# A change to a kernel

A Trainium2 kernel in raw Bass for eight cores. Each change is traced through the code before it is run; then its result is given, and at the end why.

## The inputs

From the reference program:

~~~python
kernel_name = 'mk_seq_preln_d1_jaxref_1024_9df861'
~~~

The reference program's inputs, by name, type and shape, before any split over the cores:

~~~text
L0_attn_x: float32 [4, 4096, 1024]
L0_attn_W_qkv: float32 [3072, 1024]
L0_attn_conv_w: float32 [3072, 1, 4]
L0_attn_W_z: float32 [1024, 1024]
L0_attn_W_b: float32 [16, 1024]
L0_attn_W_a: float32 [16, 1024]
L0_attn_dt_bias: float32 [16]
L0_attn_A_log: float32 [16]
L0_attn_W_out: float32 [1024, 1024]
L0_ffn_G1_R: float32 [1, 32, 4, 32]
L0_ffn_G2_R: float32 [4, 16, 1, 16]
L0_ffn_G1_I: float32 [1, 32, 4, 32]
L0_ffn_G2_I: float32 [4, 16, 1, 16]
L0_ffn_bias_real: float32 [512]
L0_ffn_bias_imag: float32 [512]
~~~

## The kernel

This version passes the check below. Parts that the changes do not touch are left out, as marked.

~~~python
import numpy as np
import contextlib
import concourse.bass as bass
import concourse.mybir as mybir
F32 = mybir.dt.float32
BF16 = mybir.dt.bfloat16
AF = mybir.ActivationFunctionType
ALU = mybir.AluOpType
H, HD, D, CDIM = 16, 64, 1024, 3072
# ... lines 10 to 17 stand in the diff
    W_qkv, conv_w, W_z = f("L0_attn_W_qkv"), f("L0_attn_conv_w"), f("L0_attn_W_z")
    W_b, W_a, W_out = f("L0_attn_W_b"), f("L0_attn_W_a"), f("L0_attn_W_out")
    dtb, alog = f("L0_attn_dt_bias"), f("L0_attn_A_log")
    br, bi = f("L0_ffn_bias_real"), f("L0_ffn_bias_imag")
    wall = np.concatenate([W_qkv, W_z], 0)
    wcat = np.ascontiguousarray(
        wall.reshape(32, 128, 8, 128).transpose(0, 3, 2, 1).reshape(32, 128, 1024))
    wout = np.ascontiguousarray(
        W_out.T.reshape(8, 128, 1024).transpose(1, 0, 2).reshape(128, 8192))
    wab = np.ascontiguousarray(
        np.concatenate([W_a, W_b], 0).reshape(32, 8, 128).transpose(2, 1, 0).reshape(128, 256))
    cw = np.ascontiguousarray(
        conv_w[:, 0, :].reshape(24, 128, 4).transpose(1, 0, 2).reshape(128, 96))
    p = np.arange(128)
    r = p % 32
    isa = (r < 16).astype(np.float32)
    hh = r % 16
    prow = np.zeros((128, 6), np.float32)
    prow[:, 0] = np.where(isa > 0, 1.0, -1.0)
    prow[:, 1] = np.where(isa > 0, dtb[hh], 0.0)
    prow[:, 2] = np.where(isa > 0, alog[hh], 0.0)
    prow[:, 3] = np.where(isa > 0, -1.0, 1.0)
    prow[:, 4] = isa
    prow[:, 5] = np.where(isa > 0, 0.0, -0.5)
    sel = np.zeros((128, 128), np.float32)
    mask32 = np.zeros((128, 32), np.float32)
    for q in range(128):
        if r[q] < 16:
# ... lines 46 to 59 stand in the diff
        return np.repeat(g, 16, axis=1).transpose(1, 0, 2, 3).reshape(128, 512)
    def t2(G2):
        g = np.transpose(G2[:, :, 0, :], (2, 0, 1)).reshape(16, 64)
        return np.tile(g, (8, 1))
# ... lines 64 to 76 stand in the diff
    common = {k: np.ascontiguousarray(v, dtype=np.float32) for k, v in common.items()}
    in_maps = []
    for core in range(8):
        b, half = core // 2, core % 2
        m = dict(common)
        m["x"] = np.ascontiguousarray(x[b])
        m["half"] = np.array([[half]], np.int32)
# ... lines 84 to 91 stand in the diff
    def mark(self, ins):
        ins.then_inc(self.h, 1)
        self.v += 1
        return (self, self.v)
    def need(self, *toks):
        for tok in toks:
# ... lines 98 to 111 stand in the diff
        return (self, self.v)
    def gotr(self, lane, out, in_):
        lane.e.dma_start_transpose(out=out, in_=in_).then_inc(self.h, 16)
        self.v += 16
        return (self, self.v)
    @property
    def tok(self):
        return (self, self.v)
def build_program():
    nc = bass.Bass("TRN2", target_bir_lowering=False)
    es = contextlib.ExitStack()
    def din(name, shape):
        return nc.dram_tensor(name, list(shape), F32, kind="ExternalInput").ap()
    def dint(name, shape, dt):
        return nc.dram_tensor(name, list(shape), dt, kind="Internal").ap()
    d_x = din("x", [8 * TT, D])
    d_half = nc.dram_tensor("half", [1, 1], mybir.dt.int32, kind="ExternalInput").ap()
    d_w = din("wcat", [32, 128, 1024])
    d_wout = din("woutd", [128, 8192])
    d_wab = din("wab", [128, 256])
    d_cw = din("cw", [128, 96])
# ... lines 133 to 146 stand in the diff
    wscr = dint("wscr", [32, 128, 1024], BF16)
# ... lines 148 to 161 stand in the diff
    zT = sb("s_zT", [128, 8, TT])
    ksq = [sb(f"s_ksq{i}", [128, TT]) for i in range(NK)]
    qsq = sb("s_qsq", [128, 8, 128])
    eb = sb("s_eb", [128, 8, TT])
    xa = [sb(f"s_xa{i}", [128, D], F32) for i in range(2)]
    x2 = [sb(f"s_x2{i}", [128, D], F32) for i in range(3)]
    lnx = [sb(f"s_lnx{i}", [128, D]) for i in range(2)]
    ln2 = sb("s_ln2", [128, D])
    ln2T = [sb(f"s_ln2T{i}", [128, 8, 128]) for i in range(2)]
    vtok = sb("s_vtok", [128, 1024])
    ktil = sb("s_ktil", [128, 1024])
    dsb = sb("s_dsb", [128, 2048])
    o2 = dsb[:, 0:1024]
    og = sb("s_og", [128, 1024])
    gated = sb("s_gated", [128, 1024])
    rb = sb("s_rb", [128, 8, 128], F32)
    S_f = sb("s_S", [128, 512], F32)
    S_b = sb("s_Sb", [128, 512])
    ind51 = sb("s_ind51", [51, 2048])
    b3 = [sb(f"s_b3{i}", [51, TT]) for i in range(2)]
    ga = sb("s_ga", [128, 128], F32)
    gA = sb("s_gA", [128, 128], F32)
    gt = sb("s_gt", [128, 128], F32)
    gEK = ga
    gEA = sb("s_gEA", [128, 128])
    a3 = sb("s_a3", [128, 3, 128])
    ekT = [sb(f"s_ekT{i}", [128, 128], F32) for i in range(2)]
# ... lines 189 to 197 stand in the diff
    cw = sb("s_cw", [128, 24, 4], F32)
# ... lines 199 to 213 stand in the diff
    facc = x2[1][:, 512:1024]
    ftmp = x2[2][:, 0:512]
    pR = [es.enter_context(nc.psum_tensor(f"pR{i}", [128, 512], F32))[:] for i in range(3)]
    pG = es.enter_context(nc.psum_tensor("pG", [128, 512], F32))[:]
    pA = es.enter_context(nc.psum_tensor("pA", [128, 1024], F32))[:]
    pB = es.enter_context(nc.psum_tensor("pB", [128, 1024], F32))[:]
    pAb = pA.bitcast(BF16)
    sems = {}
    def sem(name):
        if name not in sems:
# ... lines 224 to 237 stand in the diff
        q_tr, q_tr2 = slots("qtr", 2), slots("qtq", 2)
        q_y = slots("qy", 3)
        q_c = slots("qc", 21)
        q_a, q_e = slots("qa", 1)[0], slots("qe", 4)
        q_b3 = slots("qb", 3)
        q_i = slots("qi", 1)[0]
# ... lines 244 to 250 stand in the diff
        def xrow(m):
            return d_x[m * 128:(m + 1) * 128, :]
        def xbuf(m):
            return x2[m - 2] if m in (2, 3) else xa[m % 2]
        xa_tok, norm_tok = {}, {}
        def x_load(m):
            if m >= 4 * NT or m in xa_tok:
                return
# ... lines 259 to 270 stand in the diff
        for val, col in ((1e-5, 0), (1.0, 1), (1e-6, 2), (6.4e-11, 3)):
# ... lines 272 to 278 stand in the diff
        G.need(t_mem)
        def cc_order(u):
            if u < NPRE:
                return list(range(8, 24))
            return list(range(8, 24)) + list(range(0, 8)) + list(range(24, 32))
        w_uses = [(u, cc) for u in range(NT) for cc in cc_order(u)]
        d_uses = [(u, cc) for (u, cc) in w_uses if cc < 24]
        w_pos = {k: i for i, k in enumerate(w_uses)}
        d_pos = {k: i for i, k in enumerate(d_uses)}
        def w_issue(i):
            if i >= len(w_uses):
                return
            u, cc = w_uses[i]
            sl = i % NW
            prev = proj_tok.get(w_uses[i - NW]) if i >= NW else None
            if cc in wscr_tok:
                Y.need(prev, q_ws[sl].tok, wscr_tok[cc])
                w_tok[i] = q_w[sl].go(Y, wr[sl], wscr[cc])
            else:
                G.need(prev, q_ws[sl].tok)
                w_tok[i] = q_wc[sl].go(G, wr[sl], d_w[cc])
                wscr_tok[cc] = None
# ... lines 301 to 305 left out
        def d_issue(i):
# ... lines 307 to 309 left out
            sl = i % ND
# ... lines 311 to 337 left out
        def rstd(bn, tok):
# ... lines 339 to 341 left out
            return S.mark(S.e.activation(out=bn[:, 15:16], in_=bn[:, 14:15], func=AF.Exp,
                                         scale=-0.5))
# ... lines 344 to 347 left out
        def ln1_norm(m):
            if m >= 4 * NT:
                return
            u, c = m // 4, m % 4
            bn = bnA[m % 2]
            V.need(rs_tok[m], tr_tok.get(m - 2))
            norm_tok[m] = V.mark(V.e.tensor_scalar(
                out=lnx[m % 2], in0=xbuf(m), scalar1=bn[:, 12:13], scalar2=bn[:, 15:16],
                op0=ALU.subtract, op1=ALU.mult))
            Y.need(norm_tok[m], stream_done.get(u - 2))
            tr_tok[m] = q_tr[m % 2].gotr(Y, lnxT[u % 2][:, :, c * 128:(c + 1) * 128], lnx[m % 2])
            x_load(m + 4 if m < 2 else m + 2)
        ring_free = [None, None, None]
        ring_i = [0]
        def ring():
            i = ring_i[0] % 3
# ... lines 364 to 372 stand in the diff
        lhalo_tok = [None]
        ksq_i = [0]
        pend_k2 = []
        gate_read = [None]
        def proj_mm(u, cc):
            i = w_pos[(u, cc)]
            P.need(w_tok[i], *[tr_tok[4 * u + c] for c in range(4)])
            k, ps = ring()
            w = wr[i % NW]
            for dc in range(8):
                ins = P.e.matmul(ps, w[:, dc * 128:(dc + 1) * 128], lnxT[u % 2][:, dc, :],
# ... lines 384 to 455 stand in the diff
            proj_tok[(u, cc)] = t
            w_keep(i)
            w_issue(i + NW)
            S.need(t, og_tok.get(4 * (u - 1 - NPRE) + 3))
            z_tok[(u, cc)] = ring_free[k] = S.mark(S.e.activation(
                out=zT[:, cc - 24, :], in_=ps, func=AF.Silu))
# ... lines 462 to 465 left out
        def gates_a(u):
            P.need(*[tr_tok[4 * u + c] for c in range(4)])
            P.need(t_wab, gate_free[0])
            for dc in range(8):
                for c in range(4):
                    ins = P.e.matmul(pG[32 * c:32 * c + 32, 0:128], wab[:, dc, :],
# ... lines 472 to 474 left out
        def gates_b(u):
            S.need(gtok["ab"], t_prow, gtok.get("At"))
            t = S.mark(S.e.activation(out=ga, in_=pG[:, 0:128], func=AF.Exp,
                                      scale=prow[:, 0:1], bias=prow[:, 1:2]))
# ... lines 479 to 518 left out
            gtok["bias"] = V.mark(V.e.tensor_tensor(out=gcol[:, 0:1], in0=gA[:, 127:128],
                                                    in1=prow[:, 4:5], op=ALU.mult))
        def gates_d(u):
            S.need(gtok["bias"], gtok.get("tr"))
            t_ek = S.mark(S.e.activation(out=gEK, in_=gA, func=AF.Exp, scale=prow[:, 3:4],
                                         bias=gcol[:, 0:1]))
# ... lines 525 to 549 left out
        ek_tok, ek_done = {}, {}
        eb_tok = {}
        def eb_load(u):
# ... lines 553 to 557 left out
            for par in range(2):
                src = escr[u - NPRE].rearrange("h c t -> h (c t)")[par:16:2, :]
# ... lines 560 to 567 left out
        exp_tok = {}
        U_tok, S_tok, Sb_tok, Sg_tok = {}, {}, {}, {}
        ss_tok, ssb_tok, r_tok, o2_tok = {}, {}, {}, {}
        gat_tok, out_tok, x2_tok, x2ld_tok, y_tok, yst_tok = {}, {}, {}, {}, {}, {}
        qt_tok, qsq_tok = {}, {}
        norm2_tok, l2_tok, l2st_tok, l2rs_tok, ffn_tok = {}, {}, {}, {}, {}
# ... lines 574 to 580 left out
        def tvk(g):
            t, c = g // 4, g % 4
            P.need(*psA_free[0])
            P.need(t_i128b, silu_tok[(t, 23)], silu_tok[(t, 15)])
            po = post[t % 2]
            for j in range(8):
                ins = P.e.transpose(out=pAb[:, j * 128:(j + 1) * 128],
                                    in_=po[:, 16 + j, c * 128:(c + 1) * 128], identity=i128b)
            t1_ = P.mark(ins)
            for j in range(8):
                ins = P.e.transpose(out=pAb[:, 1024 + j * 128:1024 + (j + 1) * 128],
                                    in_=po[:, 8 + j, c * 128:(c + 1) * 128], identity=i128b)
            t2_ = P.mark(ins)
            e = ekT[t % 2]
            V.need(t1_, ek_tok[t], U_tok.get(g - 1))
            tv[g] = V.mark(V.e.tensor_tensor(
                out=vtok.rearrange("p (h w) -> p h w", w=64),
                in0=pAb[:, 0:1024].rearrange("p (h w) -> p h w", w=64),
                in1=e[:, 32 * c + 16:32 * c + 32, None].broadcast_to([128, 16, 64]), op=ALU.mult))
            V.need(t2_)
            tk[g] = V.mark(V.e.tensor_tensor(
                out=ktil.rearrange("p (h w) -> p h w", w=64),
                in0=pAb[:, 1024:2048].rearrange("p (h w) -> p h w", w=64),
                in1=e[:, 32 * c:32 * c + 16, None].broadcast_to([128, 16, 64]), op=ALU.mult))
            psA_free[0] = [tk[g]]
            if c == 3:
                ek_done[t] = (tk[g],)
        def decay(n, h2):
            t, c = NPRE + n // 4, n % 4
# ... lines 610 to 629 stand in the diff
            P.need(*fr[0])
            po = post[t % 2]
            sl = slice(c * 128, (c + 1) * 128)
            P.need(silu_tok[(t, 7)])
            for ql in range(4):
                cc = h2 * 4 + ql
                for par in range(2):
                    rows = slice(par * 64, par * 64 + 64)
                    ins = P.e.matmul(ps[:, par * 512 + ql * 128:par * 512 + (ql + 1) * 128],
                                     po[rows, 8 + cc, sl], po[rows, cc, sl],
                                     start=True, stop=True, tile_position=(par * 64, 0))
            tok = P.mark(ins)
            V.need(tok, exp_tok[(n, h2)])
            dd = dsb[:, h2 * 1024:(h2 + 1) * 1024]
            (P0_tok, P1_tok)[h2][n] = V.mark(V.e.tensor_tensor(out=dd, in0=ps, in1=dd, op=ALU.mult))
            fr[0] = [V_last()]
        def V_last():
            return (V, V.v)
        def qtil(n):
            t, c = NPRE + n // 4, n % 4
            sl = slice(c * 128, (c + 1) * 128)
            V.need(*eb_tok[t])
            V.need(silu_tok[(t, 7)])
            qt_tok[n] = V.mark(V.e.tensor_tensor(out=eb[:, :, sl], in0=post[t % 2][:, 0:8, sl],
                                                 in1=eb[:, :, sl], op=ALU.mult))
            G.need(silu_tok[(t, 7)], ss_tok.get(n - 1))
            qsq_tok[n] = G.mark(G.e.tensor_tensor(out=qsq, in0=post[t % 2][:, 0:8, sl],
                                                  in1=post[t % 2][:, 0:8, sl], op=ALU.mult))
        def oT(n):
            t, c = NPRE + n // 4, n % 4
            g = 4 * t + c
            sl = slice(c * 128, (c + 1) * 128)
# ... lines 662 to 664 left out
            for hb in range(2):
                if hb == 1:
                    P.need(P1_tok[n])
                for h in range(8 * hb, 8 * hb + 8):
                    cc, par = h // 2, h % 2
# ... lines 670 to 673 left out
                for h in range(8 * hb, 8 * hb + 8):
                    cc, par = h // 2, h % 2
                    rows = slice(par * 64, par * 64 + 64)
                    ins = P.e.matmul(pB[rows, cc * 128:(cc + 1) * 128],
                                     S_b[rows, cc * 64:(cc + 1) * 64], eb[rows, cc, sl],
                                     start=False, stop=(h % 8 >= 6),
                                     tile_position=(par * 64, par * 64))
                halves.append(P.mark(ins))
            oT_tok[n] = halves[1]
            V.need(z_tok[(t, 31)], gat_tok.get(n - 1))
            for hb in range(2):
                hc = slice(hb * 512, hb * 512 + 512)
                S.need(halves[hb])
                o2_tok[n] = S.mark(S.e.activation(out=o2[:, hc], in_=pB[:, hc], func=AF.Square))
                V.need(o2_tok[n])
                og_tok[n] = V.mark(V.e.tensor_tensor(
                    out=og[:, hc].rearrange("p (a b) -> p a b", a=4),
                    in0=pB[:, hc].rearrange("p (a b) -> p a b", a=4),
                    in1=zT[:, 4 * hb:4 * hb + 4, sl], op=ALU.mult))
# ... lines 693 to 706 stand in the diff
                cc, par = h // 2, h % 2
                ins = P.e.matmul(pA[par * 64:par * 64 + 64, cc * 64:(cc + 1) * 64],
                                 ktil[:, h * 64:(h + 1) * 64], vtok[:, h * 64:(h + 1) * 64],
                                 start=(h < 2), stop=(h >= 14), tile_position=(0, par * 64))
            U_tok[g] = P.mark(ins)
            if c == 3 and t < NPRE:
# ... lines 713 to 731 stand in the diff
                G.need(S_tok[g], oT_tok.get(n))
                Sb_tok[g] = G.mark(G.e.tensor_copy(out=S_b, in_=S_f))
            if c == 3:
# ... lines 735 to 751 stand in the diff
                out=gated.rearrange("p (a b) -> p a b", a=8),
                in0=og.rearrange("p (a b) -> p a b", a=8), in1=rb, op=ALU.mult))
        def xr_load(n):
            if n >= 4 * NOWN:
                return
            Y.need(yst_tok.get(n - 3), ffnw[0])
            x2ld_tok[n] = q_x2[n % 3].go(Y, x2[n % 3], xrow(4 * NPRE + n))
        def outproj(n):
            P.need(*psB_free[0])
            P.need(gat_tok[n], late["wout"])
            for cc in range(8):
                for hf in range(2):
                    ins = P.e.matmul(pB[:, hf * 512:(hf + 1) * 512],
                                     gated[:, cc * 128:(cc + 1) * 128],
                                     wout[:, cc, hf * 512:(hf + 1) * 512],
# ... lines 767 to 769 left out
            x2_tok[n] = V.mark(V.e.tensor_tensor(out=x2[n % 3], in0=pB, in1=x2[n % 3], op=ALU.add))
            psB_free[0] = [x2_tok[n]]
        def ln2_stats(n):
            bn = bnB[n % 2]
            V.need(x2_tok[n], norm2_tok.get(n - 2))
            V.e.bn_stats(out=bn[:, 0:6], in_=x2[n % 3][:, 0:512])
            t = V.mark(V.e.bn_stats(out=bn[:, 6:12], in_=x2[n % 3][:, 512:1024]))
# ... lines 777 to 780 left out
        def ln2_norm(n):
            bn = bnB[n % 2]
            V.need(l2rs_tok[n], l2_tok.get(n - 1))
            t = norm2_tok[n] = V.mark(V.e.tensor_scalar(
                out=ln2, in0=x2[n % 3], scalar1=bn[:, 12:13], scalar2=bn[:, 15:16],
# ... lines 786 to 803 stand in the diff
            yst_tok[n] = q_y[n % 3].go(Y, y[n * 128:(n + 1) * 128, :], x2[n % 3])
        def unfold():
            toks = [cload(Y, ft1[0], d_t1[0]), cload(Y, ft1[1], d_t1[1]),
                    cload(Y, ft2[0], d_t2[0]), cload(Y, ft2[1], d_t2[1])]
            V.need(*toks)
            t = None
            for k in range(2):
                for rc in range(4):
                    a = ft1[k][:, rc * 128:(rc + 1) * 128]
                    for c in range(4):
                        V.need(t)
                        t = V.mark(V.e.tensor_tensor(
                            out=(facc if c == 0 else ftmp).rearrange("p (b e) -> p b e", b=32),
                            in0=a[:, c * 32:(c + 1) * 32, None].broadcast_to([128, 32, 16]),
                            in1=ft2[k][:, None, c * 16:(c + 1) * 16].broadcast_to([128, 32, 16]),
# ... lines 819 to 826 left out
                    if k == 0:
                        V.e.tensor_copy(out=wbig[:, rc, 0:512], in_=facc)
                        yield
                        t = V.mark(V.e.tensor_copy(out=wbig[:, 4 + rc, 512:1024], in_=facc))
                    else:
                        V.e.tensor_copy(out=wbig[:, rc, 512:1024], in_=facc)
                        yield
                        t = V.mark(V.e.tensor_scalar(out=wbig[:, 4 + rc, 0:512], in0=facc,
                                                     scalar1=-1.0, scalar2=None, op0=ALU.mult))
                    yield
            ffnw[0] = t
        unfolding = [None]
        def uf(k):
# ... lines 840 to 861 stand in the diff
        ln1_rstd(1)
        for m in range(4):
            ln1_norm(m)
            if m < 2:
                ln1_stats(m + 2)
                ln1_rstd(m + 2)
# ... lines 868 to 882 stand in the diff
                u = t + 1
                g = 4 * t + s
                own = NPRE <= t < NT
                att = 0 <= t < NT
                n = g - 4 * NPRE
# ... lines 888 to 890 left out
                streaming = u < NT
                if streaming:
                    E = E_own[s] if u >= NPRE else list(range(8 + 4 * s, 12 + 4 * s))
# ... lines 894 to 909 stand in the diff
                            zproj(u, Z.pop(0))
                            uf(RATE)
                n1, n2 = n - 1, n - 2
                on1 = 0 <= n1 < 4 * NOWN
                on2 = 0 <= n2 < 4 * NOWN
                ln1_rstd(m)
                if on2:
# ... lines 917 to 945 stand in the diff
                    i51_load(n + 1) if s < 3 or not streaming else None
                    xr_load(n)
                if own:
                    qk(n, 0)
                fc(1)
                if own:
# ... lines 952 to 955 left out
                if streaming and s == 2:
                    gates_e(u)
                if own:
                    oT(n)
                fc(1 if own else 8)
                fz(1)
                if att:
                    state(g)
                if streaming and s == 3:
                    eb_load(u)
                    if u >= NPRE:
                        i51_load(4 * (u - NPRE))
# ... lines 968 to 972 left out
                fc(8)
                fz(2)
# ... lines 975 to 981 stand in the diff
                    stream_done[u] = (P, P.v)
                ln1_stats(m + 1)
# ... lines 984 to 987 left out
                if t == max(NPRE - 3, -1) and s == 3:
                    late["wout"] = cload(G, wout.rearrange("p a b -> p (a b)"), d_wout)
                if t == NPRE - 2 and s == 3:
                    G.need(stream_done[NPRE - 1])
                    lhalo_tok[0] = G.mark(G.e.tensor_copy(
                        out=lhalo, in_=lnxT[(NPRE - 1) % 2][:, :, 508:512]))
        for q in (q_w + q_wc + q_ws + q_d + q_ds + q_xa + q_x2 + q_tr + q_tr2 + q_y + q_c + q_b3 + q_eb
                  + q_rb + q_e + [q_a, q_i, q_r]):
            if q.v > 0:
                Y.need(q.tok)
# ... lines 998 to 1003 stand in the diff
        emit(0, SPLIT)
    with nc.Else():
        emit(SPLIT, 8 - SPLIT)
# ... lines 1007 to 1009 left out
def kernel(**inputs):
    in_maps = host_prep(inputs)
    nc = build_program()
    res = run_bass_kernel_spmd(nc, in_maps, core_ids=list(range(8)))
    out = np.empty((4, 4096, 1024), np.float32)
    cut = SPLIT * TT
# ... lines 1016 to 1022 left out
~~~

## The check

Each version is built for the chip and then run in the instruction-level simulator with its race detector on. The run must end, and the outputs must be finite and agree with the reference within bounds. A version can fail by a data race, a semaphore race, a deadlock, NaN or inf, wrong values, a read of memory that it has not written, or a refusal by the build. The simulator fills memory that was never written with NaN and refuses most reads of bytes that still belong to an earlier tile.

## Change 1, to the kernel above

~~~diff
--- before.py
+++ after.py
@@ -10,8 +10,7 @@
 TT = 512
 SPLIT = 5
 NCH = 4
-MASKNEG = -57344.0
-NW, ND, NP, NK = 5, 6, 8, 3
+NW, ND, NP, NK = 5, 6, 7, 4
 def host_prep(inputs):
     f = lambda k: np.asarray(inputs[k], np.float32)
     x = f("L0_attn_x")
@@ -46,14 +45,12 @@
             par = r[q] % 2
             sel[q, par * 64:(par + 1) * 64] = 1.0
             mask32[q, (q // 32) * 8 + r[q] // 2] = 1.0
-    bones = np.zeros((128, 8, 16), np.float32)
+    bones = np.zeros((128, 8, 32), np.float32)
     bones32 = np.zeros((128, 8, 32), np.float32)
     for cc in range(8):
         for par in range(2):
-            bones[par * 64:(par + 1) * 64, cc, 2 * cc + par] = 1.0
+            bones[par * 64:(par + 1) * 64, cc, 16 * (cc % 2) + par] = 1.0
             bones32[par * 64:(par + 1) * 64, cc, 16 + 2 * cc + par] = 1.0
-    mneg = np.where(np.arange(128)[:, None] > np.arange(128)[None, :],
-                    np.float32(MASKNEG), np.float32(0.0))
     ind16 = -np.repeat(np.eye(16, dtype=np.float32), 128, axis=1)
     def t1(G1):
         g = np.transpose(G1[0], (2, 1, 0)).reshape(4, 8, 4, 32)
@@ -64,13 +61,12 @@
     common = dict(
         wcat=wcat, woutd=wout, wab=wab, cw=cw, prow=prow,
         sel=sel, mask32=mask32,
-        bones=bones.reshape(128, 128), bonesq=(bones * 0.004096).reshape(128, 128),
+        bones=bones.reshape(128, 256), bonesq=(bones * 0.004096).reshape(128, 256),
         bones32=bones32.reshape(128, 256),
         i128=np.eye(128, dtype=np.float32),
-        masknegT=np.ascontiguousarray(mneg.T),
         ind48=np.tile(ind16, (3, 1)),
         ones3=np.ones((3, 512), np.float32),
-        biasri=np.concatenate([br, bi]).reshape(2, 512),
+        biasri=np.concatenate([br, bi]).reshape(1, 1024),
         t1r=t1(f("L0_ffn_G1_R")), t2r=t2(f("L0_ffn_G2_R")),
         t1i=t1(f("L0_ffn_G1_I")), t2i=t2(f("L0_ffn_G2_I")),
     )
@@ -84,8 +80,9 @@
         in_maps.append(m)
     return in_maps
 class Lane:
-    def __init__(self, eng, sem):
+    def __init__(self, eng, name, sem):
         self.e = eng
+        self.name = name
         self.h = sem
         self.v = 0
         self.seen = {}
@@ -98,14 +95,15 @@
             if tok is None:
                 continue
             src, val = tok
-            if val <= 0 or self.seen.get(id(src), 0) >= val:
+            if val <= 0 or self.seen.get(src.name, 0) >= val:
                 continue
             self.e.wait_ge(src.h, val)
-            self.seen[id(src)] = val
+            self.seen[src.name] = val
 class Slot:
-    def __init__(self, sem):
+    def __init__(self, name, sem, begun):
+        self.name = name
         self.h = sem
-        self.v = 0
+        self.v = 16 * begun
     def go(self, lane, out, in_):
         lane.e.dma_start(out=out, in_=in_).then_inc(self.h, 16)
         self.v += 16
@@ -133,14 +131,13 @@
     d_prow = din("prow", [128, 6])
     d_sel = din("sel", [128, 128])
     d_mask32 = din("mask32", [128, 32])
-    d_bones = din("bones", [128, 128])
-    d_bonesq = din("bonesq", [128, 128])
+    d_bones = din("bones", [128, 256])
+    d_bonesq = din("bonesq", [128, 256])
     d_bones32 = din("bones32", [128, 256])
     d_i128 = din("i128", [128, 128])
-    d_mneg = din("masknegT", [128, 128])
     d_ind48 = din("ind48", [48, 2048])
     d_ones3 = din("ones3", [3, 512])
-    d_bias = din("biasri", [2, 512])
+    d_bias = din("biasri", [1, 1024])
     d_t1 = [din("t1r", [128, 512]), din("t1i", [128, 512])]
     d_t2 = [din("t2r", [128, 64]), din("t2i", [128, 64])]
     y = nc.dram_tensor("y", [SPLIT * TT, D], F32, kind="ExternalOutput").ap()
@@ -148,14 +145,14 @@
     dscr = dint("dscr", [24, 128, 512], BF16)
     ascr = dint("ascr", [SPLIT, 4, 32, 3, 128], BF16)
     escr = dint("escr", [SPLIT, 16, 4, 128], BF16)
-    rscr = dint("rscr", [SPLIT * NCH, 16, 128], F32)
+    rscr = dint("rscr", [SPLIT * NCH, 128, 128], F32)
     sb = lambda name, shape, dt=BF16: es.enter_context(nc.sbuf_tensor(name, shape, dt))[:]
     wout = sb("s_wout", [128, 8, 1024])
     wbig = sb("s_wbig", [128, 8, 1024])
     wr = [sb(f"s_w{i}", [128, 1024]) for i in range(NW)]
     dr = [sb(f"s_d{i}", [128, 512]) for i in range(ND)]
     lnxT = [sb(f"s_lnxT{i}", [128, 8, TT]) for i in range(2)]
-    pre = [sb(f"s_pre{i}", [128, 516]) for i in range(NP)]
+    pre = sb("s_pre", [128, NP, 516])
     halo = sb("s_halo", [128, 24, 4])
     lhalo = sb("s_lhalo", [128, 8, 4])
     post = [sb(f"s_post{i}", [128, 24, TT]) for i in range(2)]
@@ -189,9 +186,8 @@
     gam = [sb(f"s_gam{i}", [128, 32], F32) for i in range(2)]
     gcol = sb("s_gcol", [128, 2], F32)
     rhs32 = sb("s_rhs32", [128, 32], F32)
-    ssb = sb("s_ssb", [16, 128], F32)
-    lnr = sb("s_lnr", [16, 128], F32)
-    r32 = sb("s_r32", [16, 128], F32)
+    ssb = sb("s_ssb", [128, 128], F32)
+    r32 = sb("s_r32", [128, 128], F32)
     bnA = [sb(f"s_bnA{i}", [128, 16], F32) for i in range(2)]
     bnB = [sb(f"s_bnB{i}", [128, 16], F32) for i in range(2)]
     wab = sb("s_wab", [128, 8, 32])
@@ -199,15 +195,12 @@
     prow = sb("s_prow", [128, 8], F32)
     sel = sb("s_sel", [128, 128], F32)
     mask32 = sb("s_mask32", [128, 32], F32)
-    bones = sb("s_bones", [128, 8, 16])
-    bonesq = sb("s_bonesq", [128, 8, 16])
+    bones = sb("s_bones", [128, 8, 32])
+    bonesq = sb("s_bonesq", [128, 8, 32])
     bones32 = sb("s_bones32", [128, 8, 32])
     i128f = sb("s_i128f", [128, 128], F32)
     i128b = sb("s_i128b", [128, 128])
-    itile4 = i128b[:, None, :].broadcast_to([128, 4, 128])
-    mnegT = sb("s_mnegT", [128, 128])
-    biasb = sb("s_biasb", [33, 512])
-    onesr = sb("s_onesr", [33, 128])
+    biasb = sb("s_biasb", [128, 1024])
     cst = sb("s_cst", [128, 4], F32)
     ft1 = [x2[0][:, 0:512], x2[0][:, 512:1024]]
     ft2 = [x2[1][:, 0:64], x2[1][:, 64:128]]
@@ -224,14 +217,28 @@
             sems[name] = es.enter_context(nc.semaphore(name))
         return sems[name]
     def slots(name, n):
-        return [Slot(sem(f"{name}{i}")) for i in range(n)]
+        return [Slot(f"{name}{i}", sem(f"{name}{i}"), f"{name}{i}" in begun) for i in range(n)]
+    begun = set()
+    def begin(eng, name, out, in_):
+        eng.dma_start(out=out, in_=in_).then_inc(sem(name), 16)
+        begun.add(name)
+    def boot():
+        for m in range(4):
+            begin(nc.sync, f"qxa{m}", x2[m - 2] if m in (2, 3) else xa[m],
+                  d_x[m * 128:(m + 1) * 128, :])
+        begin(nc.gpsimd, "qwc0", wr[0], d_w[8])
+        begin(nc.gpsimd, "qc0", wab.rearrange("p a b -> p (a b)"), d_wab)
+        begin(nc.sync, "qc1", i128f, d_i128)
+        begin(nc.sync, "qc2", cw.rearrange("p a b -> p (a b)"), d_cw)
+        begin(nc.sync, "qc3", prow[:, 0:6], d_prow)
+        begin(nc.gpsimd, "qc4", bones32.rearrange("p a b -> p (a b)"), d_bones32)
     def emit(NPRE, NOWN):
         NT = NPRE + NOWN
-        P = Lane(nc.tensor, sem("mP"))
-        V = Lane(nc.vector, sem("mV"))
-        S = Lane(nc.scalar, sem("mS"))
-        G = Lane(nc.gpsimd, sem("mG"))
-        Y = Lane(nc.sync, sem("mY"))
+        P = Lane(nc.tensor, "mP", sem("mP"))
+        V = Lane(nc.vector, "mV", sem("mV"))
+        S = Lane(nc.scalar, "mS", sem("mS"))
+        G = Lane(nc.gpsimd, "mG", sem("mG"))
+        Y = Lane(nc.sync, "mY", sem("mY"))
         q_w, q_wc, q_ws = slots("qw", NW), slots("qwc", NW), slots("qws", NW)
         q_d, q_ds = slots("qd", ND), slots("qds", ND)
         q_xa, q_x2 = slots("qxa", 4), slots("qx2", 3)
@@ -244,7 +251,7 @@
         q_eb = slots("qeb", 2)
         q_r = slots("qr", 1)[0]
         q_rb = slots("qrb", 2)
-        c_i = [0]
+        c_i = [5]
         def cload(lane, out, in_):
             c_i[0] += 1
             return q_c[c_i[0] - 1].go(lane, out, in_)
@@ -259,12 +266,11 @@
             Y.need(norm_tok.get(m - 4 if m in (4, 5) else m - 2))
             xa_tok[m] = q_xa[m if m in (2, 3) else m % 2].go(Y, xbuf(m), xrow(m))
         for m in range(4):
-            xa_tok[m] = q_xa[m].go(Y, xbuf(m), xrow(m))
-        t_i128f = cload(Y, i128f, d_i128)
-        t_cw = cload(Y, cw.rearrange("p a b -> p (a b)"), d_cw)
-        t_prow = cload(Y, prow[:, 0:6], d_prow)
+            xa_tok[m] = q_xa[m].tok
+        t_wab, t_i128f, t_cw, t_prow, t_bones32 = (q_c[i].tok for i in range(5))
         t_sel = cload(Y, sel, d_sel)
         t_mask32 = cload(Y, mask32, d_mask32)
+        zero_reg = nc.gpsimd.to_reg(0.0)
         w_tok, d_tok = {}, {}
         wscr_tok, dscr_tok = {}, {}
         proj_tok, conv_tok = {}, {}
@@ -272,7 +278,6 @@
             V.e.memset(cst[:, col:col + 1], val)
         V.e.memset(S_f, 0.0)
         V.e.memset(S_b, 0.0)
-        V.e.memset(onesr, 1.0)
         t_mem = V.mark(V.e.memset(halo, 0.0))
         EPS5, ONE, EPS6, EPS11 = (cst[:, i:i + 1] for i in range(4))
         S.need(t_mem)
@@ -364,9 +369,26 @@
             ring_i[0] += 1
             P.need(ring_free[i])
             return i, pR[i]
-        pre_i = [0]
-        pre_slot, pre_ready, pre_saved = {}, {}, {}
         pre_user = [None] * NP
+        evac_tok, halo_tok = {}, {}
+        halo_saved = [t_mem]
+        def spos(u, cc):
+            return (cc - 8) % 24
+        def own_halo(u, cc):
+            return u == NPRE > 0 and cc < 8
+        def halo_in(u, E):
+            k = len([cc for cc in E if not own_halo(u, cc)])
+            V.need(*[conv_tok[x] for x in pre_user if x is not None])
+            if k:
+                p0 = spos(u, E[0])
+                V.need(halo_saved[0])
+                halo_tok[u] = V.mark(V.e.tensor_copy(out=pre[:, 0:k, 0:3],
+                                                     in_=halo[:, p0:p0 + k, 0:3]))
+        def halo_out(u, E):
+            p0, k = spos(u, E[0]), len(E)
+            V.need(evac_tok[(u, E[-1])], halo_tok[u])
+            halo_saved[0] = V.mark(V.e.tensor_copy(out=halo[:, p0:p0 + k, 0:3],
+                                                   in_=pre[:, 0:k, 512:515]))
         silu_tok, ksq_tok, k2_tok, z_tok = {}, {}, {}, {}
         att_done = {}
         og_tok = {}
@@ -384,72 +406,55 @@
                                  start=(dc == 0), stop=(dc == 7))
             t = P.mark(ins)
             return i, k, ps, t
-        def proj(u, cc):
-            if u == NPRE > 0 and cc < 8:
+        def proj(u, cc, j):
+            if own_halo(u, cc):
                 i = w_pos[(u, cc)]
                 P.need(w_tok[i], lhalo_tok[0])
                 k, ps = ring()
                 for dc in range(8):
                     ins = P.e.matmul(ps[:, 0:4], wr[i % NW][:, dc * 128:(dc + 1) * 128],
                                      lhalo[:, dc, :], start=(dc == 0), stop=(dc == 7))
-                t = P.mark(ins)
-                V.need(t)
-                th = V.mark(V.e.tensor_copy(out=halo[:, cc, 0:3], in_=ps[:, 1:4]))
-                ring_free[k] = th
-                G.need(th)
+                V.need(P.mark(ins))
+                ring_free[k] = halo_tok[u] = V.mark(V.e.tensor_copy(out=pre[:, j, 0:3],
+                                                                   in_=ps[:, 1:4]))
             i, k, ps, t = proj_mm(u, cc)
             proj_tok[(u, cc)] = t
             w_keep(i)
             w_issue(i + NW)
-            sl = pre_i[0] % NP
-            pre_i[0] += 1
-            pre_slot[(u, cc)] = sl
-            old = pre_user[sl]
-            if old is not None:
-                G.need(conv_tok[old])
-                V.need(conv_tok[old], pre_saved[old])
-            pre_user[sl] = (u, cc)
-            th = G.mark(G.e.tensor_copy(out=pre[sl][:, 0:3], in_=halo[:, cc, 0:3]))
+            pre_user[j] = (u, cc)
             V.need(t)
-            te = V.mark(V.e.tensor_copy(out=pre[sl][:, 3:515], in_=ps))
-            ring_free[k] = te
-            G.need(te, th)
-            pre_saved[(u, cc)] = G.mark(G.e.tensor_copy(out=halo[:, cc, 0:3],
-                                                        in_=pre[sl][:, 512:515]))
-            pre_ready[(u, cc)] = (te, th)
-        def k2_flush():
-            while pend_k2:
+            te = V.mark(V.e.tensor_copy(out=pre[:, j, 3:515], in_=ps))
+            ring_free[k] = evac_tok[(u, cc)] = te
+        def k2_flush(left):
+            while len(pend_k2) > left:
                 u, cc, kb = pend_k2.pop(0)
                 P.need(ksq_tok[(u, cc)], gate_read[0], t_bones32)
                 for c in range(4):
                     ins = P.e.matmul(pG[32 * c:32 * c + 32, 128:256], bones32[:, cc - 8, :],
                                      ksq[kb][:, c * 128:(c + 1) * 128],
                                      start=(cc == 8), stop=(cc == 15), tile_position=(0, 32 * c))
-                k2_tok[(u, cc)] = P.mark(ins)
-                ksq_user[kb] = k2_tok[(u, cc)]
+                k2_tok[(u, cc)] = ksq_user[kb] = P.mark(ins)
         ksq_user = [None] * NK
-        def conv(u, cc):
+        def conv(u, cc, j):
             i = d_pos[(u, cc)]
-            sl = pre_slot[(u, cc)]
-            P.need(*pre_ready[(u, cc)], d_tok[i])
+            P.need(evac_tok[(u, cc)], halo_tok[u], d_tok[i])
             k, ps = ring()
             for tap in range(4):
                 ins = P.e.matmul(ps, dr[i % ND][:, tap * 128:(tap + 1) * 128],
-                                 pre[sl][:, tap:tap + 512], start=(tap == 0), stop=(tap == 3))
+                                 pre[:, j, tap:tap + 512], start=(tap == 0), stop=(tap == 3))
             t = conv_tok[(u, cc)] = P.mark(ins)
             d_keep(i)
             d_issue(i + ND)
             S.need(t, *att_done.get(u - 2, ()))
             silu_tok[(u, cc)] = ring_free[k] = S.mark(S.e.activation(
                 out=post[u % 2][:, cc, :], in_=ps, func=AF.Silu))
-            k2_flush()
+            k2_flush(2)
             if 8 <= cc < 16:
                 kb = ksq_i[0] % NK
                 ksq_i[0] += 1
-                G.need(silu_tok[(u, cc)], ksq_user[kb])
-                ksq_tok[(u, cc)] = G.mark(G.e.tensor_tensor(
-                    out=ksq[kb], in0=post[u % 2][:, cc, :], in1=post[u % 2][:, cc, :],
-                    op=ALU.mult))
+                S.need(silu_tok[(u, cc)], ksq_user[kb])
+                ksq_tok[(u, cc)] = S.mark(S.e.activation(
+                    out=ksq[kb], in_=post[u % 2][:, cc, :], func=AF.Square))
                 pend_k2.append((u, cc, kb))
         def zproj(u, cc):
             i, k, ps, t = proj_mm(u, cc)
@@ -610,20 +615,23 @@
             ps, fr = (pB, psB_free) if h2 == 0 else (pA, psA_free)
             P.need(*fr[0])
             P.need(i51_tok[n], *[q.tok for q in q_b3])
-            P.need(late["mneg"], t_i128b, late["ind"], late["b30"], late["b31"])
+            P.need(late["ind"], late["b30"], late["b31"])
             ih = ind51[:, h2 * 1024:(h2 + 1) * 1024].rearrange(
                 "k (ql two c) -> k two ql c", ql=4, two=2, c=128)
             for par in range(2):
                 pq = ps[:, par * 512:(par + 1) * 512]
-                P.e.matmul(pq, b3[t % 2][:, c * 128:(c + 1) * 128], ih[:, par, :, :],
-                           start=True, stop=False)
-                ins = P.e.matmul(pq, mnegT, itile4, start=False, stop=True)
+                ins = P.e.matmul(pq, b3[t % 2][:, c * 128:(c + 1) * 128], ih[:, par, :, :],
+                                 start=True, stop=True)
             tok = P.mark(ins)
             D_tok[n] = tok
             S.need(tok, oT_tok.get(n - 1), ss_tok.get(n - 1))
-            exp_tok[(n, h2)] = S.mark(S.e.activation(out=dsb[:, h2 * 1024:(h2 + 1) * 1024],
-                                                     in_=ps, func=AF.Exp))
-            fr[0] = [exp_tok[(n, h2)]]
+            dd = dsb[:, h2 * 1024:(h2 + 1) * 1024]
+            fr[0] = [S.mark(S.e.activation(out=dd, in_=ps, func=AF.Exp))]
+            G.need(fr[0][0])
+            d3 = dd.rearrange("p (a b) -> p a b", a=8)
+            exp_tok[(n, h2)] = G.mark(G.e.affine_select(
+                out=d3, in_=d3, pattern=[[0, 8], [1, 128]], compare_op=ALU.is_ge, fill=zero_reg,
+                base=0, channel_multiplier=-1))
         def qk(n, h2):
             t, c = NPRE + n // 4, n % 4
             ps, fr = (pB, psB_free) if h2 == 0 else (pA, psA_free)
@@ -693,14 +701,16 @@
             psB_free[0] = [o2_tok[n], og_tok[n]]
             if c == 3:
                 att_done[t] = (oT_tok[n], qt_tok[n], qsq_tok[n])
+        def state_decay(g):
+            t, c = g // 4, g % 4
+            G.need(S_tok.get(g - 1), Sb_tok.get(g - 1), ek_tok[t])
+            gsl = gam[t % 2][:, 8 * c:8 * c + 8]
+            S3 = S_f.rearrange("p (a b) -> p a b", a=8)
+            Sg_tok[g] = G.mark(G.e.tensor_tensor(
+                out=S3, in0=S3, in1=gsl[:, :, None].broadcast_to([128, 8, 64]), op=ALU.mult))
         def state(g):
             t, c = g // 4, g % 4
             n = g - 4 * NPRE
-            G.need(S_tok.get(g - 1), ek_tok[t])
-            gsl = gam[t % 2][:, 8 * c:8 * c + 8]
-            Sg_tok[g] = G.mark(G.e.tensor_tensor(
-                out=S_f.rearrange("p (a b) -> p a b", a=8), in0=S_f.rearrange("p (a b) -> p a b", a=8),
-                in1=gsl[:, :, None].broadcast_to([128, 8, 64]), op=ALU.mult))
             P.need(*psA_free[0])
             P.need(tv[g], tk[g])
             for h in range(16):
@@ -713,19 +723,20 @@
                 att_done[t] = (U_tok[g],)
             if n >= 0:
                 P.need(o2_tok[n], qsq_tok[n], t_bones, t_bonesq)
-                for cc in range(8):
-                    P.e.matmul(pA[0:16, 512:640], bones[:, cc, :], o2[:, cc * 128:(cc + 1) * 128],
-                               start=(cc == 0), stop=False)
-                for cc in range(8):
-                    ins = P.e.matmul(pA[0:16, 512:640], bonesq[:, cc, :], qsq[:, cc, :],
-                                     start=False, stop=(cc == 7))
+                for w_, o_ in ((bones, o2.rearrange("p (a b) -> p a b", a=8)), (bonesq, qsq)):
+                    for cc in (0, 2, 4, 6, 1, 3, 5, 7):
+                        q0 = 32 * (cc // 2)
+                        ins = P.e.matmul(pA[q0:q0 + 32, 512:640], w_[:, cc, :], o_[:, cc, :],
+                                         start=(w_ is bones and cc % 2 == 0),
+                                         stop=(w_ is bonesq and cc % 2 == 1),
+                                         tile_position=(0, q0))
                 ss_tok[n] = P.mark(ins)
             V.need(U_tok[g], Sg_tok[g])
             S_tok[g] = V.mark(V.e.tensor_tensor(out=S_f, in0=S_f, in1=pA[:, 0:512], op=ALU.add))
             fr = [S_tok[g]]
             if n >= 0:
                 V.need(ss_tok[n], r_tok.get(n - 1))
-                ssb_tok[n] = V.mark(V.e.tensor_copy(out=ssb, in_=pA[0:16, 512:640]))
+                ssb_tok[n] = V.mark(V.e.tensor_copy(out=ssb, in_=pA[:, 512:640]))
                 fr.append(ssb_tok[n])
             psA_free[0] = fr
             if n >= -1:
@@ -735,17 +746,16 @@
                 ek_done[t] = (*ek_done[t], Sg_tok[g])
         def r_act(n):
             S.need(ssb_tok[n], q_r.tok)
-            t = S.mark(S.e.activation(out=lnr, in_=ssb, func=AF.Ln, scale=1.0 / 64,
-                                      bias=EPS11[0:16, :]))
+            t = S.mark(S.e.activation(out=ssb, in_=ssb, func=AF.Ln, scale=1.0 / 64, bias=EPS11))
             S.need(t)
-            r_tok[n] = S.mark(S.e.activation(out=r32, in_=lnr, func=AF.Exp, scale=-0.5))
+            r_tok[n] = S.mark(S.e.activation(out=r32, in_=ssb, func=AF.Exp, scale=-0.5))
             G.need(r_tok[n])
             q_r.go(G, rscr[n], r32)
         def r_load(n):
             G.need(q_r.tok, gat_tok.get(n - 1))
             for par in range(2):
                 q_rb[par].go(G, rb[par * 64:(par + 1) * 64, :, :],
-                             rscr[n][par:16:2, :][None, :, :].broadcast_to([64, 8, 128]))
+                             rscr[n][par:128:16, :][None, :, :].broadcast_to([64, 8, 128]))
         def gate_out(n):
             V.need(q_rb[0].tok, q_rb[1].tok, out_tok.get(n - 1))
             gat_tok[n] = V.mark(V.e.tensor_tensor(
@@ -786,18 +796,23 @@
                 op0=ALU.subtract, op1=ALU.mult))
             Y.need(t, ffn_tok.get(n - 2))
             l2_tok[n] = q_tr2[n % 2].gotr(Y, ln2T[n % 2], ln2)
+        xb_tok = {}
+        def add_bias(n):
+            G.need(norm2_tok[n], late["bias"])
+            xb_tok[n] = G.mark(G.e.tensor_tensor(out=x2[n % 3], in0=x2[n % 3], in1=biasb,
+                                                 op=ALU.add))
         def ffn(n):
             P.need(*psA_free[0])
-            P.need(l2_tok[n], ffnw[0], late["bias"])
+            P.need(l2_tok[n], ffnw[0])
             for dg in range(8):
                 for hf in range(2):
-                    P.e.matmul(pA[:, hf * 512:(hf + 1) * 512], ln2T[n % 2][:, dg, :],
-                               wbig[:, dg, hf * 512:(hf + 1) * 512], start=(dg == 0), stop=False)
-            P.e.matmul(pA[:, 0:512], onesr[0:1, :], biasb[0:1, :], start=False, stop=True)
-            ffn_tok[n] = P.mark(P.e.matmul(pA[:, 512:1024], onesr[32:33, :], biasb[32:33, :],
-                                           start=False, stop=True))
-            V.need(ffn_tok[n])
-            y_tok[n] = V.mark(V.e.tensor_tensor(out=x2[n % 3], in0=pA, in1=x2[n % 3], op=ALU.add))
+                    ins = P.e.matmul(pA[:, hf * 512:(hf + 1) * 512], ln2T[n % 2][:, dg, :],
+                                     wbig[:, dg, hf * 512:(hf + 1) * 512],
+                                     start=(dg == 0), stop=(dg == 7))
+            ffn_tok[n] = P.mark(ins)
+            V.need(ffn_tok[n], xb_tok[n])
+            y_tok[n] = V.mark(V.e.tensor_tensor(out=x2[n % 3], in0=pA, in1=x2[n % 3],
+                                                op=ALU.add))
             psA_free[0] = [y_tok[n]]
         def y_store(n):
             Y.need(y_tok[n])
@@ -840,22 +855,16 @@
             for _ in range(k):
                 if unfolding[0] is not None and next(unfolding[0], "over") == "over":
                     unfolding[0] = None
-        w_issue(0)
-        t_wab = cload(G, wab.rearrange("p a b -> p (a b)"), d_wab)
-        t_bones32 = cload(G, bones32.rearrange("p a b -> p (a b)"), d_bones32)
+        w_tok[0] = q_wc[0].tok
+        wscr_tok[w_uses[0][1]] = None
+        G.need(xa_tok[3])
+        for i in range(1, NW):
+            w_issue(i)
         t_i128b = cload(G, i128b, d_i128)
         t_bones = cload(G, bones.rearrange("p a b -> p (a b)"), d_bones)
         t_bonesq = cload(G, bonesq.rearrange("p a b -> p (a b)"), d_bonesq)
-        G.need(xa_tok[3])
-        for i in range(1, NW):
-            w_issue(i)
         late = {}
         ffnw = [None]
-        S.need(t_prow)
-        t = S.mark(S.e.activation(out=prow[:, 7:8], in_=prow[:, 2:3], func=AF.Exp))
-        V.need(t)
-        t_coef = V.mark(V.e.tensor_scalar(out=prow[:, 6:7], in0=prow[:, 7:8], scalar1=-1.0,
-                                          scalar2=None, op0=ALU.mult))
         ln1_stats(0)
         ln1_rstd(0)
         ln1_stats(1)
@@ -868,15 +877,19 @@
         for i in range(ND):
             d_issue(i)
         ln1_stats(4)
+        S.need(t_prow)
+        t = S.mark(S.e.activation(out=prow[:, 7:8], in_=prow[:, 2:3], func=AF.Exp))
+        V.need(t)
+        t_coef = V.mark(V.e.tensor_scalar(out=prow[:, 6:7], in0=prow[:, 7:8], scalar1=-1.0,
+                                          scalar2=None, op0=ALU.mult))
         E_own = [[8, 9, 10, 11, 12, 13, 14], [15, 16, 17, 18, 19, 20, 21],
                  [22, 23, 0, 1, 2, 3, 4], [5, 6, 7]]
         ZS = list(range(24, 32))
         def late_consts():
             late["ind"] = cload(G, ind51[0:48, :], d_ind48)
-            late["mneg"] = cload(G, mnegT, d_mneg)
             late["b30"] = cload(G, b3[0][48:51, :], d_ones3)
             late["b31"] = cload(G, b3[1][48:51, :], d_ones3)
-            late["bias"] = cload(G, biasb[0:33:32, :], d_bias)
+            late["bias"] = cload(G, biasb, d_bias.broadcast_to([128, 1024]))
         RATE = 3 if NPRE == 0 else 1
         for t in range(-1, NT + 1):
             for s in range(NCH):
@@ -894,16 +907,20 @@
                     Z = ZS if (u >= NPRE and s == 3) else []
                 else:
                     E, Z = [], []
-                E, C, Z = list(E), list(E), list(Z)
+                E0, E, C, Z = list(E), list(E), list(E), list(Z)
                 def fe(k=1):
                     for _ in range(k):
                         if E:
-                            proj(u, E.pop(0))
+                            j = len(E0) - len(E)
+                            proj(u, E.pop(0), j)
                             uf(RATE)
+                            if not E:
+                                halo_out(u, E0)
                 def fc(k=1):
                     for _ in range(k):
-                        if C and C[0] not in E:
-                            conv(u, C.pop(0))
+                        if C:
+                            j = len(E0) - len(C)
+                            conv(u, C.pop(0), j)
                 def fz(k=1):
                     for _ in range(k):
                         if Z:
@@ -917,29 +934,36 @@
                     ln2_rstd(n2)
                 if on1:
                     r_act(n1)
+                if streaming:
+                    halo_in(u, E)
                 if streaming and s == 0:
                     gates_a(u)
                     gates_b(u)
+                fe(1)
+                k2_flush(0)
                 if streaming and s == 2:
                     gates_c(u)
-                fe(1)
+                if att:
+                    tvk(g)
                 if on2:
                     ln2_norm(n2)
-                if att:
-                    tvk(g)
                 fe(1)
+                if own:
+                    decay(n, 0)
+                    qtil(n)
+                fe(2)
+                ln1_norm(m)
                 if on1:
                     r_load(n1)
                 if own:
-                    decay(n, 0)
-                    qtil(n)
-                fe(1)
-                ln1_norm(m)
-                if own:
                     decay(n, 1)
+                if on2:
+                    add_bias(n2)
                 if streaming and s == 2:
                     gates_d(u)
                 fe(8)
+                if att:
+                    state_decay(g)
                 if streaming and s == 0:
                     gates_b3(u)
                 if own:
@@ -975,7 +999,6 @@
                 if on2:
                     ffn(n2)
                 fz(8)
-                k2_flush()
                 if on2:
                     y_store(n2)
                 if streaming and s == 3:
@@ -998,6 +1021,7 @@
     for n_sem in ("mP", "mV", "mS", "mG", "mY"):
         sem(n_sem)
     es.enter_context(nc.Block())
+    boot()
     half = nc.values_load(d_half, min_val=0, max_val=1,
                           skip_runtime_bounds_check_because="the launch gives 0 or 1")
     with nc.If(half < 1):
~~~

### Trace

1. Hunks in order.
- Constants: `MASKNEG` goes; NP 8→7, NK 3→4.
- `bones`/`bonesq` become [128,8,32], column `16*(cc%2)+par`; bias becomes [1,1024].
- `Lane.seen` is keyed by name; `Slot.v` starts at 16 if begun.
- `rscr` [.,128,128]; `pre` one tensor [128,7,516]; `ssb`, `r32` on 128 partitions; `biasb` [128,1024]; `lnr`, `mnegT`, `onesr` go.
- `boot()` issues ten DMAs on qxa0-3, qwc0, qc0-4; `c_i` starts at 5; `zero_reg` is new.
- `halo_in`/`halo_out` on V replace the GpSimd halo copies; `proj`, `conv` take slot j.
- `k2_flush(left)`; `ksq` is written by ScalarE Square.
- `decay`: mask by GpSimd `affine_select` on `dsb`.
- `state_decay` is split off; `ss` matmuls cover four quadrants of pA[:,512:640].
- `r_act` in place; `r_load` stride 16; `add_bias` on G into `x2`.
- Prologue and schedule are reordered.

2. Boot counts. qc0..4 are wab, i128f, cw, prow, bones32, matching the tuple order. Each token is 16. `wr[0]` gets `d_w[8]` and `w_uses[0]` has cc 8. The casting loads sit on GpSimd. Later cloads: sel, mask32, three in the prologue, four late, wout, four in `unfold`, so 5+14=19 of 21 slots. Only one branch runs, so 16 is right in each.

3. Space per partition, in bytes: pre −1032, ksq +1024, bones pair +512, biasb +1024, lnr −512, mnegT −256, onesr −256. Net about +500.

4. Halo positions. `spos` maps cc 8..23 to 0..15 and cc 0..7 to 16..23. E=[22,23,0..4] gives p0=14, positions 14..20; [5,6,7] gives 21..23. At u=NPRE>0, s=2 has k=2 (slots 0,1) and slots 2..6 come from `ps[:,1:4]`; s=3 has k=0. For NPRE=0 the memset zeros are read, ordered by `halo_saved=[t_mem]`. Positions 16..23 are saved at u=NPRE before u=NPRE+1 reads them. Indices agree.

5. Does a write of `pre` overtake an old reader? `halo_in` waits on every `conv_tok` in `pre_user`; `fc(8)` finishes all convs in each step, so the keys exist. `halo_out` reads `pre[:,0:k,512:515]` on V; the next evacuation is behind `V.need(halo_saved[0])` when k>0. When k=0 that wait is skipped, but `V.need(rs_tok[m], …)` lies between a read and a later write. `conv` waits on `evac_tok` and the newest `halo_tok[u]`, both on mV, which cover earlier V writes. All `fe` calls precede the first `fc`, so the dropped `C[0] not in E` test is never needed.

6. `k2` timing. Own tile: s=0 convs cc 8..14; the flush inside conv(14) leaves 12,13, then 14 is appended. In s=1 `k2_flush(0)` follows `fe(1)` and clears them; cc 15 is flushed at conv(18) at the earliest? No: pending length 1 never exceeds 2, so it waits for `k2_flush(0)` in s=2, which stands just before `gates_c(u)`. The key `k2_tok[(u,15)]` exists in time. Pre tiles: 12..15 in s=1, the rest flushed in s=2 likewise.
Slots: at most two pending when a new `kb` is taken, of four, so the slot's previous user is flushed and `ksq_user[kb]` is current.
pG is one bank. `gates_b` has S read `pG[:,0:128]` in s=0 while P writes `pG[:,128:256]`; the first flush is now at conv(11) rather than conv(9), later than before. Its `ring()` waits for a Silu issued on S after `gates_b`. `gate_read` is set in lines left out. `gates_a` start matmuls come before cc 8 starts its group and the next `gates_a` after cc 15; `gates_c..e` are left out.

7. Mask. The old mask zeroed partition > column. `affine_select` computes column − partition ≥ 0 and keeps those, filling 0: the same triangle. Unmasked entries of exp may be large or inf in `dsb` before the fill; the select overwrites them rather than multiplying, so they do not reach `qk`. `qk` waits on `exp_tok`, now the G token. The bank is freed by the S token, correct since G does not touch PSUM. `dsb` is SBUF, legal for GpSimd. S's write of `dd` still waits on `oT_tok`, `ss_tok` of n−1; the G select of n−1 precedes those through `qk`.

8. `ss` matmuls. Quadrant q0=32·(cc//2); even cc of `bones` starts, once per quadrant. The Trainium skill, "PSUM — Partial Sum Buffer", states that a start clears bits only in the written quadrants of that bank, and that groups in different quadrants are independent. Odd cc and all `bonesq` accumulate. Head 2cc+par lands on partition 32·(cc//2)+16·(cc%2)+par = 16cc+par. `rscr[n][par:128:16]` reads rows 16cc+par, eight rows. Other rows are 0, Ln(6.4e-11) ≈ −23.5, exp(11.7) finite. All 128 partitions are written before `ssb` copies them.

9. In-place `ssb`. V's next copy waits on `r_tok.get(n-1)`, the Exp that now reads `ssb`; `r_act(n-1)` is emitted at the top of step n, before `state`. Exp waits on Ln by `S.need(t)`, and `q_r.tok` guards `r32`.

10. `state_decay`. It waits on `S_tok[g-1]` and `Sb_tok[g-1]`, the copy that reads `S_f`. For g=0 the `S_f` memset is behind `G.need(t_mem)`. `S_tok[g]` waits on `Sg_tok[g]`. The read of `gam` is covered by `ek_done` at c==3.

11. `add_bias(n2)`. It writes `x2[n2%3]` after `norm2_tok[n2]`, the last V reader (stats precede it through `l2rs_tok`); `ln2_norm(n2)` is emitted earlier in the step. `xr_load(n)` targets slot n%3, different from (n−2)%3, and waits on `yst_tok[n-3]`. `y_tok` waits on `xb_tok`. The bias layout [br|bi] matches the old halves; the DMA casts on G from a broadcast source, which the Trainium skill, "DMA: Bandwidth & Descriptors", allows.

12. Can the reordering deadlock? G order in a step includes, in this order, select(n,0), qsq, `r_load(n1)`, select(n,1), add_bias, state_decay. Each waits only on instructions emitted earlier, and every token is looked up after its producer is emitted, so program order stays a valid schedule. `gate_out(n1)` position is left out; `q_rb` tokens are read there, and `r_load` still precedes `fe(8)`. If `gate_out` stood before that point it would appear in the hunk's context, and it does not. `t_coef` is still formed before the loop.

13. Weighing. No printed line gives a certain fault. The riskiest new accesses are the shared `pre` writes, closed by `V.need(*[conv_tok[x] for x in pre_user …])`, and the in-place select, closed by `V.need(tok, exp_tok[(n, h2)])`. Residual risks are the k=0 step without `halo_saved`, overflow in the unmasked exp, and space. The forecast is a pass.

Verdict before the run: it passes the check (chance of passing: 66 in 100).

### Result

The version produced NaN or inf.

~~~text
NonfiniteError: dt.float32@pB_set:[[1024, 128], [1, 1024]]_acted has 45912 nonfinite elements, 35.028076171875%
~~~

## Trying a fix

The message names an activation whose operand is all of `pB`, 128 partitions by 1024 columns. 45912 of 131072 elements are nonfinite, which is 35.03 percent. That shape fits the `AF.Exp` in `decay(n, 0)`. The change dropped the `mnegT` matmul, so the 8 x 8128 = 65024 elements with partition above column now reach Exp with likely large positive exponents. Exp stores inf before `affine_select` runs. Step 7 saw this and dismissed it, but the run refuses the inf itself. The repair must bound the exponent before Exp and leave the kept triangle alone. A cap of 80 in PSUM gives at most about 5.5e34, finite in `dsb`, and keeps the GpSimd mask. A cap of 0 could cut kept entries if the left-out gate lines add key norms. The `h2 == 1` half in `pA` shares the lines.

~~~diff
--- before.py
+++ after.py
@@ -625,5 +625,8 @@
             tok = P.mark(ins)
             D_tok[n] = tok
-            S.need(tok, oT_tok.get(n - 1), ss_tok.get(n - 1))
+            V.need(tok)
+            t_cap = V.mark(V.e.tensor_scalar(out=ps, in0=ps, scalar1=80.0, scalar2=None,
+                                             op0=ALU.min))
+            S.need(t_cap, oT_tok.get(n - 1), ss_tok.get(n - 1))
             dd = dsb[:, h2 * 1024:(h2 + 1) * 1024]
             fr[0] = [S.mark(S.e.activation(out=dd, in_=ps, func=AF.Exp))]
~~~

The cap makes every Exp result finite, and the select then zeroes the unwanted triangle. VectorE waits for the matmuls, ScalarE for VectorE, and the bank is still freed by the ScalarE token, so emission order remains a valid schedule. No space is added. The write is fp32, which PSUM takes. Remaining risks are `affine_select` with `zero_reg`, which may not have run yet, kept exponents above 80, and a later race in the reordered halo or bias steps that the first stop hid. Chance of passing: 77 in 100.

The patched version passed the check.

The patched version passed. Every Exp input in `decay` is capped first, so no overflow forms there and the `affine_select` mask stays. This removes the inf that was refused in `pB` and caps the `pA` half, which the run had not reported, in the same way, without showing how large kept exponents grow. Where no kept exponent is above 80, what `dsb` holds after the select is the same with the cap as without it, so the cap serves the check and need not change any output. That left-out gate lines may add key norms was a guess, and a kept exponent above 80 would be altered. It gives up the direct step from matmul to Exp: VectorE now stands between. It was not run on a chip.

## Why change 1 failed

The deciding rule comes from the message: the simulator rejects a nonfinite activation result at the instruction, whatever overwrites it later.

Before change 1, `P.e.matmul(pq, mnegT, itile4, start=False, stop=True)` added −57344 where partition > column, so Exp gave 0 there.

By the code the triangle is replaced with `zero_reg` before `qk` reads it, so likely only the checker objects; the chip case is not run.

The trace in hindsight. Step 7 assumed without checking that only values reaching an output count: "the select overwrites them rather than multiplying, so they do not reach `qk`." The check lists "NaN or inf" as a failure of its own, without limiting it to the outputs. Step 13 listed "overflow in the unmasked exp" as residual and still forecast a pass.

Step 5 is also wrong that `V.need(rs_tok[m], …)` lies between the `halo_out` read and the next `pre` write. `ln1_norm(m)` comes before the `fe(8)` that issues `halo_out` in a seven-entry step, and after the next step's first `fe` calls. The patched version leaves those lines unchanged and passes, so the check did not fault them. The counts in steps 2, 3, 6 and 8 hold.

To carry over. When a change moves a mask from before an Exp to after it, check whether the entries to be discarded can overflow. The simulator stops on a nonfinite activation result even if the next instruction overwrites it.
